# Chunk tables turned through the tensor engine, one-row keep table with a broadcast load, and numbered padding for the source index array

A Trainium2 kernel in raw Bass, reviewed for correctness before it was run.

## The reference

~~~python
import numpy as np
import jax
import jax.numpy as jnp
def _softmax(x, axis=-1):
    return jax.nn.softmax(x, axis=axis)
def _gelu(x):
    return jax.nn.gelu(x, approximate=True)
def _silu(x):
    return jax.nn.silu(x)
def _sigmoid(x):
    return jax.nn.sigmoid(x)
def _layernorm(x, axis=-1, eps=1e-05):
    m = jnp.mean(x, axis=axis, keepdims=True)
    v = jnp.var(x, axis=axis, keepdims=True)
    return (x - m) / jnp.sqrt(v + eps)
def _scatter_add(tgt, idx, src, axis=0):
    return tgt.at[idx].add(src)
def _segment_sum(src, seg, n):
    return jax.ops.segment_sum(src, seg, n)
kernel_name = 'mk_gnn_resnorm_d2_gnn_r8_248d2e'
def setup_inputs(seed: int=0):
    np.random.seed(seed)
    _w = jnp.asarray
    def _rec_inputs():
        import jax
        import jax.numpy as jnp
        _gk = jax.random.key(seed)
        x = -0.0003713 + 1 * jax.random.normal(jax.random.fold_in(_gk, 1), (6250, 256), jnp.float32)
        src = jax.random.randint(jax.random.fold_in(_gk, 2), (200000,), 0, 6250, jnp.int32)
        dst = jax.random.randint(jax.random.fold_in(_gk, 3), (200000,), 0, 6250, jnp.int32)
        _o = jnp.argsort(dst, stable=True)
        src = src[_o]
        dst = dst[_o]
        edge_type_6 = jax.random.randint(jax.random.fold_in(_gk, 12), (200000,), 0, 6, jnp.int32)
        edge_type_64 = jax.random.randint(jax.random.fold_in(_gk, 13), (200000,), 0, 64, jnp.int32)
        return (x, src, dst, edge_type_6, edge_type_64)
    x, src, dst, edge_type_6, edge_type_64 = _rec_inputs()
    def _L0_gnn_setup():
        import jax, jax.numpy as jnp
        import numpy as np
        N_NODES = 6250
        N_EDGES = 62500
        IN_DIM = 256
        HID = 64
        HEADS = 4
        N_REL = 64
        key = jax.random.key(seed)
        ks = jax.random.split(key, 16)
        s = 0.02
        return {'node_features': jax.random.normal(ks[0], (N_NODES, IN_DIM), jnp.float32), 'edge_index': jax.random.randint(ks[1], (2, N_EDGES), 0, N_NODES, jnp.int32), 'edge_relations': jax.random.randint(ks[2], (N_EDGES,), 0, N_REL, jnp.int32), 'query_emb': jax.random.normal(ks[3], (IN_DIM,), jnp.float32), 'Wq': jax.random.normal(ks[4], (IN_DIM, HID * HEADS), jnp.float32) * s, 'bq': jnp.zeros((HID * HEADS,), jnp.float32), 'Wk': jax.random.normal(ks[5], (IN_DIM, HID * HEADS), jnp.float32) * s, 'bk': jnp.zeros((HID * HEADS,), jnp.float32), 'Wv': jax.random.normal(ks[6], (IN_DIM, HID * HEADS), jnp.float32) * s, 'bv': jnp.zeros((HID * HEADS,), jnp.float32), 'rel_w': jax.random.normal(ks[7], (N_REL, HID), jnp.float32) * s, 'Wo': jax.random.normal(ks[8], (HID * HEADS, IN_DIM), jnp.float32) * s, 'bo': jnp.zeros((IN_DIM,), jnp.float32), 'gamma': jnp.ones((IN_DIM,), jnp.float32), 'beta': jnp.zeros((IN_DIM,), jnp.float32)}
    _L0_gnn_all = _L0_gnn_setup()
    _L0_gnn_in = {k: v for k, v in _L0_gnn_all.items() if k in ('query_emb', 'Wq', 'bq', 'Wk', 'bk', 'Wv', 'bv', 'rel_w', 'Wo', 'bo', 'gamma', 'beta')}
    del _L0_gnn_all
    def _L1_gnn_setup():
        import jax, jax.numpy as jnp
        import numpy as np
        N_NODES = 6250
        N_EDGES = 50000
        D_IN = 256
        D_OUT = 256
        N_REL = 6
        N_HEADS = 4
        key = jax.random.key(seed)
        ks = jax.random.split(key, 12)
        s_in = 1.0 / np.sqrt(D_IN)
        s_out = 1.0 / np.sqrt(D_OUT)
        return {'x': jax.random.normal(ks[0], (N_NODES, D_IN), dtype=jnp.float32), 'edge_index': jax.random.randint(ks[1], (2, N_EDGES), 0, N_NODES, dtype=jnp.int64), 'edge_types': jax.random.randint(ks[2], (N_EDGES,), 0, N_REL, dtype=jnp.int64), 'W': jax.random.uniform(ks[3], (N_REL, D_IN, D_OUT), jnp.float32, -s_in, s_in), 'b': jax.random.uniform(ks[4], (N_REL, D_OUT), jnp.float32, -s_in, s_in), 'in_proj_w': jax.random.uniform(ks[5], (3 * D_OUT, D_OUT), jnp.float32, -s_out, s_out), 'in_proj_b': jnp.zeros((3 * D_OUT,), jnp.float32), 'attn_out_w': jax.random.uniform(ks[6], (D_OUT, D_OUT), jnp.float32, -s_out, s_out), 'attn_out_b': jnp.zeros((D_OUT,), jnp.float32), 'proj_w': jax.random.uniform(ks[7], (D_OUT, D_OUT), jnp.float32, -s_out, s_out), 'proj_b': jax.random.uniform(ks[8], (D_OUT,), jnp.float32, -s_out, s_out)}
    _L1_gnn_all = _L1_gnn_setup()
    _L1_gnn_in = {k: v for k, v in _L1_gnn_all.items() if k in ('W', 'b', 'in_proj_w', 'in_proj_b', 'attn_out_w', 'attn_out_b', 'proj_w', 'proj_b')}
    del _L1_gnn_all
    return {'x': x, 'src': src, 'dst': dst, 'edge_type_6': edge_type_6, 'edge_type_64': edge_type_64, 'L0_gnn_query_emb': _L0_gnn_in['query_emb'], 'L0_gnn_Wq': _L0_gnn_in['Wq'], 'L0_gnn_bq': _L0_gnn_in['bq'], 'L0_gnn_Wk': _L0_gnn_in['Wk'], 'L0_gnn_bk': _L0_gnn_in['bk'], 'L0_gnn_Wv': _L0_gnn_in['Wv'], 'L0_gnn_bv': _L0_gnn_in['bv'], 'L0_gnn_rel_w': _L0_gnn_in['rel_w'], 'L0_gnn_Wo': _L0_gnn_in['Wo'], 'L0_gnn_bo': _L0_gnn_in['bo'], 'L0_gnn_gamma': _L0_gnn_in['gamma'], 'L0_gnn_beta': _L0_gnn_in['beta'], 'L1_gnn_W': _L1_gnn_in['W'], 'L1_gnn_b': _L1_gnn_in['b'], 'L1_gnn_in_proj_w': _L1_gnn_in['in_proj_w'], 'L1_gnn_in_proj_b': _L1_gnn_in['in_proj_b'], 'L1_gnn_attn_out_w': _L1_gnn_in['attn_out_w'], 'L1_gnn_attn_out_b': _L1_gnn_in['attn_out_b'], 'L1_gnn_proj_w': _L1_gnn_in['proj_w'], 'L1_gnn_proj_b': _L1_gnn_in['proj_b']}
def reference(x, src, dst, edge_type_6, edge_type_64, L0_gnn_query_emb, L0_gnn_Wq, L0_gnn_bq, L0_gnn_Wk, L0_gnn_bk, L0_gnn_Wv, L0_gnn_bv, L0_gnn_rel_w, L0_gnn_Wo, L0_gnn_bo, L0_gnn_gamma, L0_gnn_beta, L1_gnn_W, L1_gnn_b, L1_gnn_in_proj_w, L1_gnn_in_proj_b, L1_gnn_attn_out_w, L1_gnn_attn_out_b, L1_gnn_proj_w, L1_gnn_proj_b):
    import jax
    import jax.numpy as jnp
    def _L0_gnn_ref(node_features, edge_index, edge_relations, query_emb, Wq, bq, Wk, bk, Wv, bv, rel_w, Wo, bo, gamma, beta):
        import jax, jax.numpy as jnp
        import numpy as np
        N_NODES = 6250
        N_EDGES = 62500
        IN_DIM = 256
        HID = 64
        HEADS = 4
        N_REL = 64
        N = node_features.shape[0]
        D = rel_w.shape[1]
        H = Wq.shape[1] // D
        enh = node_features + 0.1 * query_emb[None, :]
        Q = (enh @ Wq + bq).reshape(N, H, D)
        K = (enh @ Wk + bk).reshape(N, H, D)
        V = (enh @ Wv + bv).reshape(N, H, D)
        src, dst = (edge_index[0], edge_index[1])
        rel = rel_w[edge_relations]
        mod_k = K[src] + 0.2 * rel[:, None, :]
        scores = jnp.einsum('ehd,ehd->eh', Q[dst], mod_k) / D ** 0.5
        seg_max = jax.ops.segment_max(scores, dst, num_segments=N)
        ex = jnp.exp(scores - seg_max[dst])
        denom = jax.ops.segment_sum(ex, dst, num_segments=N)
        w = ex / denom[dst]
        agg = jax.ops.segment_sum(w[:, :, None] * V[src], dst, num_segments=N)
        deg = jax.ops.segment_sum(jnp.ones((src.shape[0],), jnp.float32), dst, num_segments=N)
        msgs = jnp.where(deg[:, None, None] > 0, agg, V)
        out = msgs.reshape(N, H * D) @ Wo + bo
        x = out + node_features
        mu = jnp.mean(x, axis=-1, keepdims=True)
        var = jnp.var(x, axis=-1, keepdims=True)
        return (x - mu) / jnp.sqrt(var + 1e-05) * gamma + beta
    def _L1_gnn_ref(x, edge_index, edge_types, W, b, in_proj_w, in_proj_b, attn_out_w, attn_out_b, proj_w, proj_b):
        import jax, jax.numpy as jnp
        import numpy as np
        N_NODES = 6250
        N_EDGES = 50000
        D_IN = 256
        D_OUT = 256
        N_REL = 6
        N_HEADS = 4
        num_nodes = x.shape[0]
        hd = D_OUT // N_HEADS
        transformed = jnp.einsum('ni,rio->rno', x, W) + b[:, None, :]
        src, dst = (edge_index[0], edge_index[1])
        msgs = transformed[edge_types, src]
        agg = jnp.zeros((N_REL, num_nodes, D_OUT), x.dtype).at[edge_types, dst].add(msgs)
        s = jnp.transpose(agg, (1, 0, 2))
        qkv = s @ in_proj_w.T + in_proj_b
        q, k, v = jnp.split(qkv, 3, axis=-1)
        q = q.reshape(num_nodes, N_REL, N_HEADS, hd)
        k = k.reshape(num_nodes, N_REL, N_HEADS, hd)
        v = v.reshape(num_nodes, N_REL, N_HEADS, hd)
        scores = jnp.einsum('nrhd,nshd->nhrs', q, k) / np.sqrt(hd)
        probs = jax.nn.softmax(scores, axis=-1)
        attn = jnp.einsum('nhrs,nshd->nrhd', probs, v).reshape(num_nodes, N_REL, D_OUT)
        attended = attn @ attn_out_w.T + attn_out_b
        aggregated_output = attended.mean(axis=1)
        out = (aggregated_output + x[:, :D_OUT]) @ proj_w.T + proj_b
        return out
    edge_index = jnp.stack([src, dst])
    x = _layernorm(x + _L0_gnn_ref(x, edge_index, edge_type_64, L0_gnn_query_emb, L0_gnn_Wq, L0_gnn_bq, L0_gnn_Wk, L0_gnn_bk, L0_gnn_Wv, L0_gnn_bv, L0_gnn_rel_w, L0_gnn_Wo, L0_gnn_bo, L0_gnn_gamma, L0_gnn_beta), axis=-1)
    x = _layernorm(x + _L1_gnn_ref(x, edge_index, edge_type_6, L1_gnn_W, L1_gnn_b, L1_gnn_in_proj_w, L1_gnn_in_proj_b, L1_gnn_attn_out_w, L1_gnn_attn_out_b, L1_gnn_proj_w, L1_gnn_proj_b), axis=-1)
    return x
_drawn_inputs = setup_inputs
def setup_inputs(seed=0):
    import zlib
    import numpy as np
    out = dict(_drawn_inputs(seed))
    spreads = {'L0_gnn_bq': (0.0, 0.8),
     'L0_gnn_bk': (0.0, 2.0),
     'L0_gnn_bv': (0.0, 0.487),
     'L0_gnn_bo': (0.0, 0.279),
     'L0_gnn_gamma': (1.0, 0.2),
     'L0_gnn_beta': (0.0, 0.1),
     'L1_gnn_in_proj_b': (0.0, 0.283),
     'L1_gnn_attn_out_b': (0.0, 0.1)}
    factors = {'L0_gnn_query_emb': 8.0,
     'L0_gnn_Wq': 8.0,
     'L0_gnn_Wk': 8.0,
     'L0_gnn_Wv': 5.354,
     'L0_gnn_rel_w': 37.832,
     'L0_gnn_Wo': 2.891,
     'L1_gnn_b': 3.132}
    for name, (base, spread) in spreads.items():
        noise = np.random.default_rng([zlib.crc32(name.encode()), seed]).standard_normal(out[name].shape)
        drawn = base * np.exp(spread * noise) if base else spread * noise
        out[name] = jnp.asarray(drawn.astype(out[name].dtype))
    for name, factor in factors.items():
        out[name] = (out[name] * factor).astype(out[name].dtype)
    return out
~~~

## The kernel before

This version passed the check below.

Parts that the change does not touch are left out, as marked.

~~~python
from contextlib import ExitStack
import concourse.bass as bass
from concourse import mybir
ALU = mybir.AluOpType
ACT = mybir.ActivationFunctionType
AXX = mybir.AxisListType.X
F32 = mybir.dt.float32
BF16 = mybir.dt.bfloat16
I32 = mybir.dt.int32
U16 = mybir.dt.uint16
P = 128
N = 6250
E = 200000
D = 256
H = 4
HD = D // H
R6 = 6
R64 = 64
EPAD = 392 * 512
HEADS = -(-E // 512)
FAR = 1 << 20
BIG = float(2 ** 100)
EPS = 1e-5
NB = -(-N // P)
C0 = 128
WQ = 32
NQ = NB * P // WQ
K0 = -(-(E // C0 + NQ + 1) // 8) * 8
VP = 2 * HD + 1
KV = 2 * D
KVW = KV + 32
VAT, KAT = (15, 400), 144
RING = 16
WN = 21
WR = WN * R6
SBW = 12
UN = 250
NU = N // UN
NW = NU * SBW
IW = 304
C1 = 128
CHUNKS4 = 25
CHUNKS = SBW * CHUNKS4 // 4
K1 = NU * CHUNKS
RING1 = 25
ACCS = 8
CHUNKS_OF_ROWS = -(-(E // C1 + NU + 1) // 32) * 32
# ... lines 48 to 50 left out
class Scope:
# ... lines 52 to 56 left out
    def sb(self, name, shape, dt=F32):
        return self.ctx.enter_context(self.nc.sbuf_tensor(f"{self.tag}_{name}", shape, dt))
    def ps(self, name, shape, dt=F32):
        return self.ctx.enter_context(self.nc.psum_tensor(f"{self.tag}_{name}", shape, dt))
    def sem(self, name):
        if not self.give_back:
            return self.ctx.enter_context(self.nc.semaphore(f"{self.tag}_{name}"))
        self.sems.append(self.nc.alloc_semaphore(f"{self.tag}_{name}"))
# ... lines 65 to 68 left out
class Count:
    def __init__(self, sem):
        self.sem, self.n = sem, 0
    def up(self, ins):
        self.n += 1
        ins.then_inc(self.sem, 1)
# ... lines 75 to 77 left out
def prepare_phase(nc, a, t):
    with ExitStack() as ctx:
# ... lines 80 to 94 left out
        keycol = s.sb("keycol", [P, 1])
        rank = s.sb("rank", [P, 1])
        place = s.sb("place", [NU, NU])
        mine = s.sb("mine", [NU, NU, SBW])
        of_unit = s.sb("of_unit", [NU, 3, SBW])
        spread = s.sb("spread", [NU, NU, SBW])
        sorted_start = s.sb("sorted_start", [P, NW])
        base = s.sb("base", [P, NW + 1])
        pad_i = s.sb("pad_i", [2, EPAD - E], I32)
        heads_i = s.sb("heads_i", [1, HEADS], I32)
        heads_r = s.sb("heads_r", [1, HEADS])
        heads = s.sb("heads", [P, HEADS])
        junk = s.sb("junk", [P, 512])
        pcol_i = s.sb("pcol_i", [P, 1], I32)
        bounds = s.sb("bounds", [P, 2, GB1])
        cnt = s.sb("cnt", [P, 2, GB1])
        cnt2 = s.sb("cnt2", [P, 2, GB1])
        crow = s.sb("crow", [P, 2, GB1])
        crow_i = s.sb("crow_i", [P, 2, GB1], I32)
# ... lines 114 to 130 left out
        rows_i = s.sb("rows_i", [P, G0, 4, P], I32)
        rows_f = [s.sb(f"rows_f{i}", [P, 2, P]) for i in range(2)]
        ours = s.sb("ours", [P, NU])
        ours_end = s.sb("ours_end", [P, NU])
        ours_beg = s.sb("ours_beg", [P, NU])
        ours_edge = s.sb("ours_edge", [P, NU])
        ours_step = s.sb("ours_step", [P, NU])
        chunk_f = s.sb("chunk_f", [P, G1])
        chunk_i = s.sb("chunk_i", [P, G1], I32)
        chunk_slot = s.sb("chunk_slot", [P, G1], U16)
        chunk_landed = s.sb("chunk_landed", [P, G1], U16)
        edge_f = s.sb("edge_f", [P, G2])
        edge_i = s.sb("edge_i", [P, G2], I32)
        past_f = s.sb("past_f", [P, G2])
        uses_f = s.sb("uses_f", [P, G2])
        uses = s.sb("uses", [P, G2], U16)
        rows_b = s.sb("rows_b", [P, G0, 2, C0], BF16)
        rngrow = s.sb("rngrow", [P, G1 * P + 1])
        win = s.sb("win", [1, G0 * P])
        win_i = s.sb("win_i", [1, G0 * P], I32)
        rload_i = s.sb("rload_i", [1, G0 * P], I32)
        w = s.sb("w", [P, 2, 3 * D])
        bqcol = s.sb("bqcol", [P, 2])
        bq8 = s.sb("bq8", [P, 2])
        qcol = s.sb("qcol", [P, 2])
# ... lines 156 to 162 left out
        rt = [s.sb(f"rt{i}", [R64, 4, P]) for i in range(2)]
        p_b = s.ps("pb", [P, 512])
        p_rows = s.ps("prows", [P, 512])
        p_t = s.ps("pt", [P, 512])
        p_q = s.ps("pq", [P, 512])
        p_kv = [s.ps(f"pkv{i}", [P, 512]) for i in range(2)]
        p_r = [s.ps(f"pr{i}", [P, 512]) for i in range(2)]
        dst_padded = s.sem("dst_padded")
        arrays_padded = s.sem("arrays_padded")
        rel_ps = s.sem("rel_ps")
        rel_done = s.sem("rel_done")
        heads_in = s.sem("heads_in")
        iota_done = s.sem("iota_done")
        dve = Count(s.sem("dve_done"))
        pe = Count(s.sem("pe_done"))
        gathered = [s.sem(f"gathered{i}") for i in range(GB0 + GB1)]
        rows_in = [s.sem(f"rows_in{i}") for i in range(G0)]
        rows0_out = s.sem("rows0_out")
        tables_out = s.sem("tables_out")
# ... lines 182 to 195 left out
        W_LOADS = 6 + 1 + 1 + 2
        plan = {}
        GK = (G0, G1)
        GB = (GB0, GB1)
        NR = (NQ, NW)
        CS = (C0, C1)
# ... lines 202 to 215 left out
        with nc.Block() as block:
            @block.vector
            def _(eng):
                v = nc.vector
                def link(ins):
                    eng.wait_ge(dve.sem, dve.up(ins))
                    return dve.n
                taken = {"pe": 0}
                def product():
                    taken["pe"] += 1
                    eng.wait_ge(pe.sem, taken["pe"])
                def diagonals(d, of, g, n):
                    return link(v.tensor_tensor(diag[d][:, 0:n, :], t.ident[:, :].unsqueeze(1).to_broadcast([P, n, P]),
# ... lines 229 to 301 left out
                def first_of_rows():
                    link(v.scalar_tensor_tensor(edge_f[:, :], step[:, 0:G2], float(C1), edge_f[:, :],
                                                ALU.mult, ALU.add))
                    link(v.tensor_scalar(edge_f[:, :], edge_f[:, :], ours_edge[:, 0:1], float(E), ALU.add, ALU.min))
                    plan["edge"] = link(v.tensor_copy(edge_i[:, :], edge_f[:, :]))
                def last_uses(k):
                    link(v.tensor_scalar(junk[:, 0:NW], srow[:, 0:NW], past_f[:, k:k + 1], 0.0,
                                         ALU.subtract, ALU.min))
                    link(v.scalar_tensor_tensor(junk[:, 0:NW], tiles[:, 0:NW], -1.0, junk[:, 0:NW],
                                                ALU.mult, ALU.max, accum_out=uses_f[:, k:k + 1]))
                def chunk_lists():
                    link(v.tensor_scalar(uses[:, :], uses_f[:, :], -1.0, float(K1), ALU.mult, ALU.min))
                    link(v.tensor_tensor(chunk_f[:, :], chunk_f[:, :], step[:, 0:G1], ALU.add))
                    link(v.tensor_scalar(chunk_f[:, :], chunk_f[:, :], float(CHUNKS_OF_ROWS - 1), None, ALU.min))
                    link(v.tensor_copy(chunk_i[:, :], chunk_f[:, :]))
                    link(v.tensor_scalar(chunk_i[:, :], chunk_i[:, :], 31, None, ALU.bitwise_and))
                    link(v.tensor_copy(chunk_slot[:, :], chunk_i[:, :]))
                    plan["chunk_lists"] = link(v.tensor_scalar(chunk_landed[:, :], chunk_f[:, :], 1.0, None, ALU.add))
                def tile_counts(L):
                    nr, cs = NR[L], CS[L]
                    product()
                    link(v.tensor_copy(srow[:, 0:P * GB[L]], (p_b, p_rows)[L][:, 0:P * GB[L]]))
                    link(v.tensor_tensor(tiles[:, 0:nr], srow[:, 1:nr + 1], srow[:, 0:nr], ALU.subtract))
                    link(v.tensor_scalar(num_i[:, 0:nr], tiles[:, 0:nr], float(cs - 1), None, ALU.add))
                    link(v.tensor_scalar(shr_i[:, 0:nr], num_i[:, 0:nr], cs.bit_length() - 1, None,
                                         ALU.logical_shift_right))
                    link(v.tensor_scalar(tiles[:, 0:nr], shr_i[:, 0:nr], 1.0, None, ALU.max))
# ... lines 329 to 421 left out
                def make_rows(L, g):
                    rf = rows_f[g % 2]
                    of = rows_i[:, g % G0, :, :]
                    eng.wait_ge(rows_in[g % G0], 48 if L == 0 else 48 + 32 + (32 if g % G0 < G2 else 0) + 32 * (g // G0))
                    if L == 1:
                        if g < G2:
# ... lines 428 to 487 left out
                tile_counts(0)
                first_edges(0)
                visit_counts()
                sort_units()
                first_edges(1)
                row_bases(0)
                ranges(0)
                layer0_lists()
                all_rows(0)
                row_bases(1)
                ranges(1)
                layer1_lists()
                all_rows(1)
                link(v.tensor_copy(t.src_head[:, :], src1[:, 0:50]))
                link(v.tensor_copy(t.row_head[:, :], row1[:, 0:50]))
            @block.gpsimd
            def _(eng):
                eng.iota(pcol_i[:, :], [[0, 1]], base=0, channel_multiplier=1).then_inc(iota_done, 2)
                eng.iota(t.iota_i[:, :], [[1, IW]], base=0, channel_multiplier=0).then_inc(iota_done, 2)
                for par in range(2):
                    eng.memset(qs[par][:, :, :, :, :], 0.0).then_inc(setup, 1)
                eng.wait_ge(w_in, 16 * W_LOADS)
                tsc = nc.gpsimd.tensor_scalar
                tsc(qcol01[:, :], qcol[:, :], 0.1, None, ALU.mult).then_inc(setup, 1)
                tsc(bq8[:, :], bqcol[:, :], 0.125, None, ALU.mult).then_inc(setup, 1)
                eng.wait_ge(dst_padded, 32)
                for L in range(2):
                    eng.wait_ge(dve.sem, plan["crow", L])
                    for g in range(GB[L]):
                        eng.indirect_dma_start(
# ... lines 518 to 523 left out
                eng.memset(t.fresh0[:, 0:1], -2.0 * BIG).then_inc(iota_done, 1)
                eng.wait_ge(arrays_padded, 16 * 6)
                def fetch(g, k, name, at):
                    eng.indirect_dma_start(
                        out=rows_i[:, g % G0, k, :], out_offset=None,
                        in_=t.pads[name].rearrange("(r c) -> r c", c=1),
                        in_offset=bass.IndirectOffsetOnAxis(ap=at[:, g:g + 1], axis=0),
                    ).then_inc(rows_in[g % G0], 16)
                eng.wait_ge(dve.sem, plan["e0", 0])
                for g in range(G0):
                    for k, name in enumerate(("src", "dst", "edge_type_64")):
                        fetch(g, k, name, e0i[0])
                eng.wait_ge(dve.sem, plan["e0", 1])
                for g in range(G0):
                    eng.wait_ge(dve.sem, plan["read", 0, g])
                    fetch(g, 1, "dst", e0i[1])
                    fetch(g, 2, "edge_type_6", e0i[1])
                eng.wait_ge(dve.sem, plan["edge"])
                for g in range(G2):
                    fetch(g, 0, "src", edge_i)
                    fetch(g, 3, "edge_type_6", edge_i)
                for g in range(G0, G1):
                    eng.wait_ge(dve.sem, plan["read", 1, g - G0])
                    fetch(g, 1, "dst", e0i[1])
                    fetch(g, 2, "edge_type_6", e0i[1])
                eng.wait_ge(dve.sem, plan["rows_b"])
                for k in range(2):
                    eng.dma_start(t.rows0[k, :].rearrange("(g p e) -> p g e", p=P, e=C0),
                                  rows_b[:, :, k, :]).then_inc(rows0_out, 16)
                eng.wait_ge(dve.sem, plan["chunk_lists"])
                for k, of in enumerate((chunk_slot, chunk_landed, uses)):
                    eng.dma_start(t.tables1[7 + k].rearrange("o (k p) -> p (o k)", p=P), of[:, :],
                                  allow_slow_non_contiguous=True).then_inc(tables_out, 16)
                eng.wait_ge(dve.sem, plan["taken", 1, G1 - 1])
                for k, of in enumerate((src1, row1, keep, need, ends, slot)):
                    rows = P if k < 3 else 1
                    eng.dma_start(t.tables1[k][0:rows, :], of[0:rows, :]).then_inc(tables_out, 16)
                eng.dma_start(t.tables1[6][:, :], ubase[:, :, :].rearrange("p u e -> p (u e)")).then_inc(tables_out, 16)
            @block.tensor
            def _(eng):
                STARTS, SPREAD, RANGES, ROWS = (8, 9), 21, (36, 67), (45, 76)
                def of_tables(n):
                    for L in range(2):
                        if n == STARTS[L]:
                            eng.wait_ge(dve.sem, plan["starts", L])
                            summed(L, GB[L], (p_b, p_rows)[L])
                    if SPREAD <= n < SPREAD + 3:
                        eng.wait_ge(dve.sem, plan["spread", n - SPREAD])
                        pe.up(eng.matmul(p_b[:, 0:NW], t.ones[0:NU, :], spread[:, :, :].rearrange("p u x -> p (u x)"),
                                         start=True, stop=True))
                    for L in range(2):
                        at = n - RANGES[L]
                        if 0 <= at < len(batches(L)):
                            eng.wait_ge(dve.sem, plan["ranges", L, at])
                            if at:
                                eng.wait_ge(dve.sem, plan["range_taken", L, at - 1])
                            summed(at % 2, batches(L)[at][1])
                        at = n - ROWS[L]
                        if 0 <= at < GK[L]:
                            eng.wait_ge(dve.sem, plan["rows", L, at])
                            if at:
                                eng.wait_ge(dve.sem, plan["taken", L, at - 1])
                            for k in ((0,) if L == 0 else (0, 1)[at >= G2:]):
                                mm = eng.transpose(p_rows[:, P * k:P * k + P], rows_f[at % 2][:, k, :], t.ident[:, :])
                            pe.up(mm)
                def summed(d, many, to=p_b):
                    pe.up(eng.matmul(to[:, 0:P * many], t.ones[:, :], diag[d][:, 0:many, :].rearrange("p g c -> p (g c)"),
                                     start=True, stop=True))
                def turn(i):
                    par = i % 2
                    eng.wait_ge(x_in[par], (i // 2) * 16 + 16)
                    if i:
                        eng.wait_ge(enh_done, i * 2)
                    for k in range(2):
                        mm = eng.transpose(p_t[:, P * k:P * k + P], x[par][:, P * k:P * k + P], t.ident[:, :])
                    mm.then_inc(x_turned, 1)
                def tile(i):
# ... lines 601 to 620 left out
                    if i >= 2:
                        eng.wait_ge(rt_done, i - 1)
                    else:
                        eng.wait_ge(rel_done, 1)
                    for k in range(2):
                        mm = eng.matmul(
                            p_r[par][0:R64, :].rearrange("p (w h n) -> p w h n", w=4, h=H)[:, :, 2 * k:2 * k + 2, :],
                            rel[:, :], qs[par][:, :, k, :, :], start=True, stop=True)
                    mm.then_inc(r_ps, 1)
                assert ROWS[1] + G1 <= 2 * NB
                eng.wait_ge(dve.sem, plan["heads_r"])
                pe.up(eng.matmul(p_b[:, 0:HEADS], t.ones[0:1, :], heads_r[:, :], start=True, stop=True))
                eng.wait_ge(w_in, 16 * W_LOADS)
                eng.transpose(p_r[0][:, 0:R64], relr[:, :, :].rearrange("t e d -> t (e d)"), t.ident[0:R64, 0:R64]
                              ).then_inc(rel_ps, 1)
                eng.wait_ge(setup, 4)
                turn(0)
                for i in range(NB):
                    tile(i)
            @block.scalar
            def _(eng):
                act = nc.scalar.activation
                for k in range(2):
                    rows = slice(P * k, P * k + P)
                    eng.dma_start(w[:, k, 2 * D:3 * D], a["L0_gnn_Wq"][rows, :]).then_inc(w_in, 16)
                    eng.dma_start(w[:, k, P:P + D], a["L0_gnn_Wk"][rows, :]).then_inc(w_in, 16)
                    eng.dma_start(w[:, k, 0:2 * D].rearrange("p (b c) -> p b c", c=P)[:, 0:4:3, :],
                                  a["L0_gnn_Wv"][rows, :].rearrange("p (b c) -> p b c", c=P)).then_inc(w_in, 16)
                eng.dma_start(bqcol[:, :], a["L0_gnn_bq"].rearrange("(k p) -> p k", p=P),
                              allow_slow_non_contiguous=True).then_inc(w_in, 16)
                eng.dma_start(qcol[:, :], a["L0_gnn_query_emb"].rearrange("(k p) -> p k", p=P),
                              allow_slow_non_contiguous=True).then_inc(w_in, 16)
                for e in range(2):
                    eng.dma_start(relr[:, e, :], a["L0_gnn_rel_w"]).then_inc(w_in, 16)
                def enhance(i, par):
# ... lines 656 to 658 left out
                    for k in range(2):
                        act(enh[par][:, k, :], p_t[:, P * k:P * k + P], ACT.Identity, bias=qcol01[:, k:k + 1]
                            ).then_inc(enh_done, 1)
                def tile(i, par, first, rows):
                    eng.wait_ge(q_ps, i + 1)
                    if not first:
# ... lines 665 to 689 left out
            def _(eng):
                eng.dma_start(heads_i[:, :], a["dst"].rearrange("(o e) -> o e", o=1)[:, 0:E:512],
                              allow_slow_non_contiguous=True).then_inc(heads_in, 16)
                eng.dma_start(t.pads["dst"][0:E].rearrange("(p f) -> p f", p=160),
                              a["dst"].rearrange("(p f) -> p f", p=160)).then_inc(dst_padded, 16)
                eng.wait_ge(dve.sem, plan["pad0"])
                eng.dma_start(t.pads["dst"][E:EPAD].rearrange("(o e) -> o e", o=1), pad_i[0:1, :]
                              ).then_inc(dst_padded, 16)
                def pad_arrays():
                    for name in ("src", "edge_type_64", "edge_type_6"):
                        eng.dma_start(t.pads[name][0:E].rearrange("(p f) -> p f", p=160),
                                      a[name].rearrange("(p f) -> p f", p=160)).then_inc(arrays_padded, 16)
                        eng.dma_start(t.pads[name][E:EPAD].rearrange("(o e) -> o e", o=1), pad_i[1:2, :]
                                      ).then_inc(arrays_padded, 16)
                def load(i, par, first, rows):
                    if not first:
                        eng.wait_ge(x_turned, i - 1)
                    eng.dma_start(x[par][0:rows, :], a["x"][bass.ds(i * P, rows), :]).then_inc(x_in[par], 16)
                    if past(i, 2):
                        store(i - 2, par)
                def store(i, par):
                    eng.wait_ge(kv_done, i + 1)
                    eng.sem_inc(t.sp_on, 1)
# ... lines 713 to 736 left out
                eng.wait_ge(rows0_out, 32)
                eng.wait_ge(tables_out, 16 * 10)
def attend_phase(nc, a, t):
    with ExitStack() as ctx:
        s = Scope(nc, ctx, "at", give_back=True)
        CH = 4
        GN = K0 // CH
        U = 8
        VE = 2 * HD + 1
        BEHIND, OUT = 2, 12
        FLOOR = -float(2 ** 90)
# ... lines 748 to 806 left out
        with nc.Block() as block:
            @block.gpsimd
            def _(eng):
                def gather(u, j, m):
                    if not exists(u):
                        return
                    if j % 4 == 0:
                        eng.wait_ge(idx_set, m // 2 + 1 if isinstance(u, int) else (m - j // 2) // 2 + j // 4 + 1)
                        eng.sem_inc(t.pool_on, 1)
                    for c in range(CH):
# ... lines 817 to 829 left out
            def _(eng):
                eng.dma_start(bk[:, :], a["L0_gnn_bk"].rearrange("(k p) -> p k", p=P),
                              allow_slow_non_contiguous=True).then_inc(bk_in, 16)
                eng.sem_inc(stored, 1)
                def load(w, b, free):
# ... lines 835 to 862 left out
                def update_constants():
                    eng.dma_start(t.wo[:, :, :], a["L0_gnn_Wo"].rearrange("(k p) n -> p k n", p=P)).then_inc(t.uw_in, 16)
                    for dst, name in ((t.gamma, "gamma"), (t.beta, "beta"), (t.bo, "bo")):
                        eng.dma_start(dst[:, :], a[f"L0_gnn_{name}"].partition_broadcast(P)).then_inc(t.uw_in, 16)
                    for k in range(2):
                        eng.dma_start(t.wr[:, k, :].rearrange("p (r o) -> p r o", r=R6),
                                      a["L1_gnn_W"][:, P * k:P * k + P, :].rearrange("r p o -> p r o")
                                      ).then_inc(t.uw_in, 16)
                    eng.dma_start(t.bv[:, :], a["L0_gnn_bv"].rearrange("(k p) -> p k", p=P),
                                  allow_slow_non_contiguous=True).then_inc(t.uw_in, 16)
                    eng.dma_start(t.br[:, :], a["L1_gnn_b"].rearrange("r o -> (r o)").partition_broadcast(P)
                                  ).then_inc(t.uw_in, 16)
# ... lines 875 to 948 left out
            def _(eng):
                act = nc.scalar.activation
                def load_rows(n, b):
                    if past(n, 4):
                        eng.wait_ge(hot_done, (n - 3) * 2)
                    at = bass.ds(n * 2 * CH * C0, 2 * CH * C0)
                    eng.dma_start(row[b][0:R64, :], t.rows0[1, at].partition_broadcast(R64)).then_inc(row_in[b], 16)
                    eng.dma_start(row[b][R64:P, :], t.rows0[0, at].partition_broadcast(P - R64)).then_inc(row_in[b], 16)
                def take_keys(u, j):
                    eng.wait_ge(k_ps, u * 2 + 2)
                    act(kt[j % 2][:, 1, :, :].rearrange("p c e -> p (c e)"), p_k[1][:, :], ACT.Identity, bias=bk[:, 1:2]
                        ).then_inc(kt_high, 1)
                def queries(u, j):
# ... lines 962 to 968 left out
                    second = past(u, 1) and j % 2 == 0
                    eng.wait_ge(rec_in, held["loads"][1 if second else 0])
                    for c in range(CH):
                        o = CH * (j % 2) + c
# ... lines 973 to 1013 left out
            def _(eng):
# ... lines 1015 to 1079 left out
                for b in range(2):
                    set_rows(2 * b, b)
                v.tensor_scalar(half[:, :], t.col[:, 0:1], float(R64), float(-R64), ALU.is_ge, ALU.mult).then_inc(setup, 1)
                eng.wait_ge(setup, 1)
                v.tensor_tensor(col64[:, :], half[:, :], t.col[:, 0:1], ALU.add).then_inc(setup, 1)
# ... lines 1085 to 1105 left out
def update_phase(nc, a, t):
    with ExitStack() as ctx:
        s = Scope(nc, ctx, "up")
        R = 3
        MASS, VALUES = 3 * VP - 1, (2 * VP - 1, VP + HD)
# ... lines 1111 to 1156 left out
        TURN, TIMES, TAKE, STORE = 3, 4, 5, 6
# ... lines 1158 to 1165 left out
        with nc.Block() as block:
            @block.sync
            def _(eng):
# ... lines 1169 to 1173 left out
                def store(i, b):
                    eng.wait_ge(x1_done, i * 2 + 2)
                    eng.sem_inc(t.sp_on, 1)
                    eng.dma_start(t.x1[bass.ds(i * P, P), :], x1[b][:, :]).then_inc(x1_out[b], 16)
                def tile(i, b, k, rows):
                    if past(i, R):
                        eng.wait_ge(outer_step, (i - R) * 3 + 3)
# ... lines 1181 to 1185 left out
                    if past(i, R):
                        eng.dma_start(x[b][0:rows, :], a["x"][bass.ds(i * P, rows), :]).then_inc(x_in[b], 16)
                    eng.dma_start(sums[b][:, 0:H * VP], t.sums0[bass.ds(i * P, P), :]).then_inc(x_in[b], 16)
                    if past(i, R):
# ... lines 1190 to 1204 left out
            def _(eng):
                tt = nc.gpsimd.tensor_tensor
                def affine(i, b):
# ... lines 1208 to 1219 left out
                    tt(z2[b][:, :], yb[:, :], x[b][:, :], ALU.add).then_inc(outer_step, 1)
                def tile(i, b, k, rows):
                    eng.wait_ge(x_in[b], k * 48 + 48)
                    if past(i, R):
# ... lines 1224 to 1231 left out
            def _(eng):
                def turn_message(i, b):
# ... lines 1234 to 1238 left out
                    mm.then_inc(turned, 1)
                def tile(i, b, k, rows):
                    eng.wait_ge(msg_t_done, i * 2 + 2)
                    if past(i, R):
# ... lines 1243 to 1280 left out
            def _(eng):
                act = nc.scalar.activation
                def deviation(i, m, var, done):
                    eng.wait_ge(var, i * 2 + 2)
                    act(dev[:, m:m + 1], mv[:, m, 1:2], ACT.Sqrt, bias=eps[:, 0:1]).then_inc(done, 1)
                def tile(i, b, k, rows):
                    if past(i, 2):
                        deviation(i - 2, 1, var1, dev1)
# ... lines 1289 to 1313 left out
            def _(eng):
# ... lines 1315 to 1361 left out
                def norm(i, m, out, of, dev_done, done):
# ... lines 1363 to 1368 left out
                    v.tensor_scalar(out[:, :], of[:, :], mv[:, m, 0:1], rdev[:, m:m + 1], ALU.subtract,
                                    ALU.mult).then_inc(done, 1)
                def take_rows(j, b, uses, m):
                    eng.wait_ge(tx_ps, j * 3 + m + 1)
                    if m == 0 and past(j, R):
                        eng.wait_ge(tx_out[b], uses * 16)
                    v.tensor_tensor(tx[b][:, 512 * m:512 * m + 512], p_r[m][:, :], br[:, 512 * m:512 * m + 512],
                                    ALU.add).then_inc(tx_done, 1)
# ... lines 1377 to 1408 left out
                def slot_uses(i, k, b):
                    return k if b == 2 else k - 1
                def tile(i, b, k, rows):
                    if rows < P:
                        eng.wait_ge(outer_step, (i - R) * 3 + 3)
# ... lines 1414 to 1424 left out
def relate_mix_phase(nc, a, out, t):
    with ExitStack() as ctx:
        s = Scope(nc, ctx, "rm")
        SN = SBW * WN
        SR = SBW * WR
        QP = 4 * WR
        HH = SN // 2
        GT = H * WN
        AHEAD, WEIGH, GATHER, NODE = 4, 2, 3, 3
        LEAD = SBW + 8
        BANKS, XR, OR, AR, IR = 3, 32, 15, 25, 75
# ... lines 1436 to 1536 left out
        TURNS = {1: (0, 2, 0), 2: (0, 2, 1), 6: (1, 0, 0), 7: (1, 0, 1), 10: (1, 1, 0), 11: (1, 1, 1)}
        W_LOADS = 6
        TABLES = 10
        NV = NW
# ... lines 1541 to 1565 left out
        with nc.Block() as block:
            @block.sync
            def _(eng):
                for o, n, name in ((0, 6, "in_proj_w"), (6, 2, "attn_out_w"), (8, 2, "proj_w")):
                    eng.dma_start(wrow[:, o:o + n, :], a[f"L1_gnn_{name}"].rearrange("(k p) n -> p k n", p=P)
                                  ).then_inc(w_in, 16)
                eng.dma_start(qkv_b[:, :], a["L1_gnn_in_proj_b"].rearrange("(k p) -> p k", p=P),
                              allow_slow_non_contiguous=True).then_inc(w_in, 16)
                eng.dma_start(out_b[:, :], a["L1_gnn_attn_out_b"].rearrange("(k p) -> p k", p=P),
                              allow_slow_non_contiguous=True).then_inc(w_in, 16)
                eng.dma_start(proj_b[:, :], a["L1_gnn_proj_b"].partition_broadcast(P)).then_inc(w_in, 16)
                for j, of in enumerate((src, row, keep)):
                    eng.dma_start(of[:, :], t.tables1[j][:, :]).then_inc(tables_in, 16)
                eng.dma_start(need[:, 4:G1 * P // 5, 0], t.tables1[3][0:1, 0:G1 * P - 20:5],
                              allow_slow_non_contiguous=True).then_inc(tables_in, 16)
                eng.dma_start(need[:, :, 1], t.tables1[8][0:1, 4:G1 * P:5], allow_slow_non_contiguous=True
                              ).then_inc(tables_in, 16)
                eng.dma_start(place[:, :], t.tables1[7][:, :]).then_inc(tables_in, 16)
                eng.dma_start(uses[:, :], t.tables1[9][:, :]).then_inc(tables_in, 16)
                for j, of in enumerate((ends, slot, ubase)):
                    eng.dma_start(of[:, :], t.tables1[4 + j][:, :]).then_inc(tables_in, 16)
                eng.wait_ge(tables_in, 16 * TABLES)
                eng.sem_inc(stored, 1)
                def store(w, end, of):
                    eng.wait_ge(acc_done, end)
                    if past(w, 1):
                        eng.wait_ge(stored, w * 16 + 1)
                    eng.dma_start(t.agg[bass.ds(w * WR, WR), :], acc[:, bass.ds(of, 1), :].rearrange("p g c -> p (g c)")
# ... lines 1594 to 1608 left out
            def _(eng):
                eng.memset(one[:, :], 1.0).then_inc(made, 1)
                eng.wait_ge(made, 1)
                eng.affine_select(member0[:, :], one[:, :], [[-R6, WN]], ALU.is_ge, 0.0, base=0,
                                  channel_multiplier=1).then_inc(made, 1)
                eng.wait_ge(made, 2)
                eng.affine_select(member[:, :], member0[:, :], [[R6, WN]], ALU.is_ge, 0.0, base=R6 - 1,
                                  channel_multiplier=-1).then_inc(made, 1)
                for q in range(4):
                    eng.memset(gd[q][:, :, :], 0.0).then_inc(gd_zero, 1)
# ... lines 1619 to 1621 left out
                for j in range(CHUNKS_OF_ROWS // 4):
                    n = j - XR // 4
                    if n == 0:
                        eng.wait_ge(tables_in, 16 * TABLES)
                    if n >= 0 and n % 2 == 0:
                        last_use = nc.values_load_multi_w_load_instructions(
# ... lines 1628 to 1642 left out
            def _(eng):
# ... lines 1644 to 1651 left out
                eng.wait_ge(made, 3)
                eng.transpose(p_sc[0][0:WN, 0:WR], member[:, :], t.ident[0:WR, 0:WR]).then_inc(mask_ps, 1)
                eng.wait_ge(mask_step, 1)
                eng.matmul(p_sc[1][0:WR, 0:WR], member_t[:, :], member_t[:, :], start=True,
                           stop=True).then_inc(mask_ps, 1)
                eng.wait_ge(mask_step, 4)
                eng.wait_ge(wt_done, 10)
                eng.wait_ge(tables_in, 16 * TABLES)
                at = {}
                def places(k, todo):
# ... lines 1662 to 1725 left out
                def turn_shares(v):
                    eng.wait_ge(shr_done, v + 1)
                    eng.transpose(p_m[0:WR, 0:P], shr[:, :], t.ident[:, :]).then_inc(gt_ps, 1)
                def gather(v, i, x):
                    last = isinstance(v, int) and v + 1 >= NV
                    eng.wait_ge(gt_done, v + 1 if last else v + 2)
                    if last:
                        eng.wait_ge(u_done, v)
# ... lines 1734 to 1813 left out
            def _(eng):
# ... lines 1815 to 1878 left out
                def store(i):
                    first = first_nodes(i)
                    eng.wait_ge(y_done, i + 1)
                    for half in range(2):
                        rows = (HH, UN - HH)[half]
                        eng.dma_start(out[bass.ds(first[half], rows), :], y[0:rows, half, :]).then_inc(y_out, 16)
                def take_keeps(k, lo, hi):
                    if isinstance(k, int):
# ... lines 1887 to 1900 left out
                    for n in range(lo, hi):
                        o = 5 * n % AR
                        act(kp[:, o:o + 5], keep[:, bass.ds(k * CHUNKS + n * 5, 5)], ACT.Copy).then_inc(kept, 1)
                def relate_rows(k, r):
                    if not relating(k, r):
# ... lines 1906 to 1908 left out
                def turn(k, r, i, x):
# ... lines 1910 to 1939 left out
                    if x == NODE + 3 and past(i, 1):
                        deviations(i - 1)
                eng.wait_ge(tables_in, 16 * TABLES)
                eng.wait_ge(mask_step, 4)
                each(eng, turn)
# ... lines 1945 to 1953 left out
            def _(eng):
# ... lines 1955 to 2089 left out
                eng.wait_ge(acc_zero, 1)
                eng.wait_ge(tables_in, 16 * TABLES)
                eng.wait_ge(gd_zero, 4)
                each(eng, turn)
# ... lines 2094 to 2101 left out
def resnorm_gnn(nc, a, out):
    with ExitStack() as ctx:
        s = Scope(nc, ctx, "g")
        t = Tensors()
        t.pads = {n: nc.dram_tensor(f"pad_{n}", [EPAD], I32, kind="Internal").ap()
                  for n in ("src", "dst", "edge_type_6", "edge_type_64")}
        t.kv = nc.dram_tensor("kv_rows", [NB * P, KV], F32, kind="Internal").ap()
        t.rows0 = nc.dram_tensor("rows0", [2, G0 * P * C0], BF16, kind="Internal").ap()
        t.sums0 = nc.dram_tensor("sums0", [NQ * WQ, H * VP], F32, kind="Internal").ap()
        t.q0 = nc.dram_tensor("q0", [NQ * P, P], F32, kind="Internal").ap()
        t.r0 = nc.dram_tensor("r0", [NQ * R64, P], F32, kind="Internal").ap()
        t.tables1 = [nc.dram_tensor(f"tables1_{k}", [P if k < 3 else 1, width], dt, kind="Internal").ap()
                     for k, (dt, width) in enumerate(((I32, G2 * P), (F32, G1 * P), (F32, G1 * P), (U16, G1 * P),
                                                      (U16, NW), (I32, NW), (I32, 2 * NU),
                                                      (U16, G1 * P), (U16, G1 * P), (U16, G2 * P)))]
        t.x1 = nc.dram_tensor("x1_rows", [NB * P, D], F32, kind="Internal").ap()
        t.tx = nc.dram_tensor("tx_rows", [NB * P * R6, D], F32, kind="Internal").ap()
        t.agg = nc.dram_tensor("agg_rows", [NW * WR, D], F32, kind="Internal").ap()
        t.iota_i = s.sb("iota_i", [P, IW], I32)
        t.iota = s.sb("iota", [P, IW])
        t.col = s.sb("col", [P, 1])
        t.ident = s.sb("ident", [P, P])
        t.ident_b = s.sb("ident_b", [P, P], BF16)
        t.ones = s.sb("ones", [P, P])
# ... lines 2126 to 2152 left out
_INS = (["x", "src", "dst", "edge_type_6", "edge_type_64"] + [f"L0_gnn_{n}" for n in _L0] +
        [f"L1_gnn_{n}" for n in _L1])
def kernel(**inputs):
# ... lines 2156 to 2161 left out
    for name in _INS:
        arr = _np.ascontiguousarray(inputs[name])
        arrays[f"in_{name}_dram"] = arr
        aps[name] = nc.dram_tensor(f"in_{name}_dram", arr.shape, _mybir.dt.from_np(arr.dtype),
                                   kind="ExternalInput").ap()
    out = nc.dram_tensor("out_0_dram", (N, D), _mybir.dt.float32, kind="ExternalOutput").ap()
# ... lines 2168 to 2171 left out
~~~

## The change

The three per-chunk lists of layer 1 (ring slot, landed count, uses) used to leave SBUF by element-strided DMAs. They are now collected as fp32 in `lists_f`, transposed by one TensorE instruction into `p_b`, cast to U16 and stored as contiguous 128-element rows. The `keep` table is the same on every partition, so only one row goes to DRAM and it is broadcast on load. The padded tail of `src` is numbered 0..703 instead of holding one constant, so that gathers made for padding touch different rows.

~~~diff
--- before.py
+++ after.py
@@ -100,8 +100,9 @@
         spread = s.sb("spread", [NU, NU, SBW])
         sorted_start = s.sb("sorted_start", [P, NW])
         base = s.sb("base", [P, NW + 1])
         pad_i = s.sb("pad_i", [2, EPAD - E], I32)
+        pad_src = s.sb("pad_src", [1, EPAD - E], I32)
         heads_i = s.sb("heads_i", [1, HEADS], I32)
         heads_r = s.sb("heads_r", [1, HEADS])
         heads = s.sb("heads", [P, HEADS])
         junk = s.sb("junk", [P, 512])
@@ -136,15 +137,14 @@
         ours_edge = s.sb("ours_edge", [P, NU])
         ours_step = s.sb("ours_step", [P, NU])
         chunk_f = s.sb("chunk_f", [P, G1])
         chunk_i = s.sb("chunk_i", [P, G1], I32)
-        chunk_slot = s.sb("chunk_slot", [P, G1], U16)
-        chunk_landed = s.sb("chunk_landed", [P, G1], U16)
+        lists_f = s.sb("lists_f", [P, 3, G1])
+        lists = s.sb("lists", [3 * G1, P], U16)
         edge_f = s.sb("edge_f", [P, G2])
         edge_i = s.sb("edge_i", [P, G2], I32)
         past_f = s.sb("past_f", [P, G2])
         uses_f = s.sb("uses_f", [P, G2])
-        uses = s.sb("uses", [P, G2], U16)
         rows_b = s.sb("rows_b", [P, G0, 2, C0], BF16)
         rngrow = s.sb("rngrow", [P, G1 * P + 1])
         win = s.sb("win", [1, G0 * P])
         win_i = s.sb("win_i", [1, G0 * P], I32)
@@ -168,8 +168,9 @@
         p_kv = [s.ps(f"pkv{i}", [P, 512]) for i in range(2)]
         p_r = [s.ps(f"pr{i}", [P, 512]) for i in range(2)]
         dst_padded = s.sem("dst_padded")
         arrays_padded = s.sem("arrays_padded")
+        pad_numbered = s.sem("pad_numbered")
         rel_ps = s.sem("rel_ps")
         rel_done = s.sem("rel_done")
         heads_in = s.sem("heads_in")
         iota_done = s.sem("iota_done")
@@ -309,15 +310,19 @@
                                          ALU.subtract, ALU.min))
                     link(v.scalar_tensor_tensor(junk[:, 0:NW], tiles[:, 0:NW], -1.0, junk[:, 0:NW],
                                                 ALU.mult, ALU.max, accum_out=uses_f[:, k:k + 1]))
                 def chunk_lists():
-                    link(v.tensor_scalar(uses[:, :], uses_f[:, :], -1.0, float(K1), ALU.mult, ALU.min))
+                    link(v.memset(lists_f[:, 2, :], float(K1)))
+                    link(v.tensor_scalar(lists_f[:, 2, 0:G2], uses_f[:, :], -1.0, float(K1), ALU.mult, ALU.min))
                     link(v.tensor_tensor(chunk_f[:, :], chunk_f[:, :], step[:, 0:G1], ALU.add))
                     link(v.tensor_scalar(chunk_f[:, :], chunk_f[:, :], float(CHUNKS_OF_ROWS - 1), None, ALU.min))
                     link(v.tensor_copy(chunk_i[:, :], chunk_f[:, :]))
                     link(v.tensor_scalar(chunk_i[:, :], chunk_i[:, :], 31, None, ALU.bitwise_and))
-                    link(v.tensor_copy(chunk_slot[:, :], chunk_i[:, :]))
-                    plan["chunk_lists"] = link(v.tensor_scalar(chunk_landed[:, :], chunk_f[:, :], 1.0, None, ALU.add))
+                    link(v.tensor_copy(lists_f[:, 0, :], chunk_i[:, :]))
+                    plan["lists_f"] = link(v.tensor_scalar(lists_f[:, 1, :], chunk_f[:, :], 1.0, None, ALU.add))
+                def take_lists():
+                    product()
+                    plan["chunk_lists"] = link(v.tensor_copy(lists[:, :], p_b[0:3 * G1, 0:P]))
                 def tile_counts(L):
                     nr, cs = NR[L], CS[L]
                     product()
                     link(v.tensor_copy(srow[:, 0:P * GB[L]], (p_b, p_rows)[L][:, 0:P * GB[L]]))
@@ -493,8 +498,9 @@
                 row_bases(0)
                 ranges(0)
                 layer0_lists()
                 all_rows(0)
+                take_lists()
                 row_bases(1)
                 ranges(1)
                 layer1_lists()
                 all_rows(1)
@@ -503,8 +509,9 @@
             @block.gpsimd
             def _(eng):
                 eng.iota(pcol_i[:, :], [[0, 1]], base=0, channel_multiplier=1).then_inc(iota_done, 2)
                 eng.iota(t.iota_i[:, :], [[1, IW]], base=0, channel_multiplier=0).then_inc(iota_done, 2)
+                eng.iota(pad_src[:, :], [[1, EPAD - E]], base=0, channel_multiplier=0).then_inc(pad_numbered, 1)
                 for par in range(2):
                     eng.memset(qs[par][:, :, :, :, :], 0.0).then_inc(setup, 1)
                 eng.wait_ge(w_in, 16 * W_LOADS)
                 tsc = nc.gpsimd.tensor_scalar
@@ -550,19 +557,19 @@
                 for k in range(2):
                     eng.dma_start(t.rows0[k, :].rearrange("(g p e) -> p g e", p=P, e=C0),
                                   rows_b[:, :, k, :]).then_inc(rows0_out, 16)
                 eng.wait_ge(dve.sem, plan["chunk_lists"])
-                for k, of in enumerate((chunk_slot, chunk_landed, uses)):
-                    eng.dma_start(t.tables1[7 + k].rearrange("o (k p) -> p (o k)", p=P), of[:, :],
-                                  allow_slow_non_contiguous=True).then_inc(tables_out, 16)
+                for k in range(3):
+                    eng.dma_start(t.tables1[7 + k].rearrange("o (k p) -> (o k) p", p=P), lists[G1 * k:G1 * k + G1, :]
+                                  ).then_inc(tables_out, 16)
                 eng.wait_ge(dve.sem, plan["taken", 1, G1 - 1])
                 for k, of in enumerate((src1, row1, keep, need, ends, slot)):
-                    rows = P if k < 3 else 1
+                    rows = P if k < 2 else 1
                     eng.dma_start(t.tables1[k][0:rows, :], of[0:rows, :]).then_inc(tables_out, 16)
                 eng.dma_start(t.tables1[6][:, :], ubase[:, :, :].rearrange("p u e -> p (u e)")).then_inc(tables_out, 16)
             @block.tensor
             def _(eng):
-                STARTS, SPREAD, RANGES, ROWS = (8, 9), 21, (36, 67), (45, 76)
+                STARTS, SPREAD, RANGES, ROWS, LISTS = (8, 9), 21, (36, 67), (45, 76), 61
                 def of_tables(n):
                     for L in range(2):
                         if n == STARTS[L]:
                             eng.wait_ge(dve.sem, plan["starts", L])
@@ -585,8 +592,12 @@
                                 eng.wait_ge(dve.sem, plan["taken", L, at - 1])
                             for k in ((0,) if L == 0 else (0, 1)[at >= G2:]):
                                 mm = eng.transpose(p_rows[:, P * k:P * k + P], rows_f[at % 2][:, k, :], t.ident[:, :])
                             pe.up(mm)
+                    if n == LISTS:
+                        eng.wait_ge(dve.sem, plan["lists_f"])
+                        pe.up(eng.transpose(p_b[0:3 * G1, 0:P], lists_f[:, :, :].rearrange("p k g -> p (k g)"),
+                                            t.ident[:, :]))
                 def summed(d, many, to=p_b):
                     pe.up(eng.matmul(to[:, 0:P * many], t.ones[:, :], diag[d][:, 0:many, :].rearrange("p g c -> p (g c)"),
                                      start=True, stop=True))
                 def turn(i):
@@ -626,9 +637,9 @@
                         mm = eng.matmul(
                             p_r[par][0:R64, :].rearrange("p (w h n) -> p w h n", w=4, h=H)[:, :, 2 * k:2 * k + 2, :],
                             rel[:, :], qs[par][:, :, k, :, :], start=True, stop=True)
                     mm.then_inc(r_ps, 1)
-                assert ROWS[1] + G1 <= 2 * NB
+                assert ROWS[1] + G1 <= 2 * NB and ROWS[0] + G0 <= LISTS < RANGES[1]
                 eng.wait_ge(dve.sem, plan["heads_r"])
                 pe.up(eng.matmul(p_b[:, 0:HEADS], t.ones[0:1, :], heads_r[:, :], start=True, stop=True))
                 eng.wait_ge(w_in, 16 * W_LOADS)
                 eng.transpose(p_r[0][:, 0:R64], relr[:, :, :].rearrange("t e d -> t (e d)"), t.ident[0:R64, 0:R64]
@@ -695,13 +706,14 @@
                 eng.wait_ge(dve.sem, plan["pad0"])
                 eng.dma_start(t.pads["dst"][E:EPAD].rearrange("(o e) -> o e", o=1), pad_i[0:1, :]
                               ).then_inc(dst_padded, 16)
                 def pad_arrays():
+                    eng.wait_ge(pad_numbered, 1)
                     for name in ("src", "edge_type_64", "edge_type_6"):
                         eng.dma_start(t.pads[name][0:E].rearrange("(p f) -> p f", p=160),
                                       a[name].rearrange("(p f) -> p f", p=160)).then_inc(arrays_padded, 16)
-                        eng.dma_start(t.pads[name][E:EPAD].rearrange("(o e) -> o e", o=1), pad_i[1:2, :]
-                                      ).then_inc(arrays_padded, 16)
+                        eng.dma_start(t.pads[name][E:EPAD].rearrange("(o e) -> o e", o=1),
+                                      pad_src[:, :] if name == "src" else pad_i[1:2, :]).then_inc(arrays_padded, 16)
                 def load(i, par, first, rows):
                     if not first:
                         eng.wait_ge(x_turned, i - 1)
                     eng.dma_start(x[par][0:rows, :], a["x"][bass.ds(i * P, rows), :]).then_inc(x_in[par], 16)
@@ -1573,16 +1585,17 @@
                               allow_slow_non_contiguous=True).then_inc(w_in, 16)
                 eng.dma_start(out_b[:, :], a["L1_gnn_attn_out_b"].rearrange("(k p) -> p k", p=P),
                               allow_slow_non_contiguous=True).then_inc(w_in, 16)
                 eng.dma_start(proj_b[:, :], a["L1_gnn_proj_b"].partition_broadcast(P)).then_inc(w_in, 16)
-                for j, of in enumerate((src, row, keep)):
+                for j, of in enumerate((src, row)):
                     eng.dma_start(of[:, :], t.tables1[j][:, :]).then_inc(tables_in, 16)
+                eng.dma_start(keep[:, :], t.tables1[2][0, :].partition_broadcast(P)).then_inc(tables_in, 16)
                 eng.dma_start(need[:, 4:G1 * P // 5, 0], t.tables1[3][0:1, 0:G1 * P - 20:5],
                               allow_slow_non_contiguous=True).then_inc(tables_in, 16)
                 eng.dma_start(need[:, :, 1], t.tables1[8][0:1, 4:G1 * P:5], allow_slow_non_contiguous=True
                               ).then_inc(tables_in, 16)
                 eng.dma_start(place[:, :], t.tables1[7][:, :]).then_inc(tables_in, 16)
-                eng.dma_start(uses[:, :], t.tables1[9][:, :]).then_inc(tables_in, 16)
+                eng.dma_start(uses[:, :], t.tables1[9][:, 0:G2 * P]).then_inc(tables_in, 16)
                 for j, of in enumerate((ends, slot, ubase)):
                     eng.dma_start(of[:, :], t.tables1[4 + j][:, :]).then_inc(tables_in, 16)
                 eng.wait_ge(tables_in, 16 * TABLES)
                 eng.sem_inc(stored, 1)
@@ -2109,12 +2122,12 @@
         t.rows0 = nc.dram_tensor("rows0", [2, G0 * P * C0], BF16, kind="Internal").ap()
         t.sums0 = nc.dram_tensor("sums0", [NQ * WQ, H * VP], F32, kind="Internal").ap()
         t.q0 = nc.dram_tensor("q0", [NQ * P, P], F32, kind="Internal").ap()
         t.r0 = nc.dram_tensor("r0", [NQ * R64, P], F32, kind="Internal").ap()
-        t.tables1 = [nc.dram_tensor(f"tables1_{k}", [P if k < 3 else 1, width], dt, kind="Internal").ap()
+        t.tables1 = [nc.dram_tensor(f"tables1_{k}", [P if k < 2 else 1, width], dt, kind="Internal").ap()
                      for k, (dt, width) in enumerate(((I32, G2 * P), (F32, G1 * P), (F32, G1 * P), (U16, G1 * P),
                                                       (U16, NW), (I32, NW), (I32, 2 * NU),
-                                                      (U16, G1 * P), (U16, G1 * P), (U16, G2 * P)))]
+                                                      (U16, G1 * P), (U16, G1 * P), (U16, G1 * P)))]
         t.x1 = nc.dram_tensor("x1_rows", [NB * P, D], F32, kind="Internal").ap()
         t.tx = nc.dram_tensor("tx_rows", [NB * P * R6, D], F32, kind="Internal").ap()
         t.agg = nc.dram_tensor("agg_rows", [NW * WR, D], F32, kind="Internal").ap()
         t.iota_i = s.sb("iota_i", [P, IW], I32)
~~~

## The check

The check is the build for the chip, then a run in the instruction-level simulator with its race detector on. The run must end, and the outputs must be finite and agree with the reference within bounds. The ways it can end:

A. it passes
B. a data race: two accesses to the same memory (SBUF, PSUM or DRAM) that nothing orders, a PSUM bank conflict among them
C. a semaphore race: a wait that different increments can meet, or an increment or clear that is not ordered with a wait and can change what the wait sees
D. deadlock or hang: instructions wait on each other for ever, whether the build finds the cycle, the simulator stops, or the run times out
E. NaN or inf turns up in an output or on the way
F. wrong values: finite, but they differ from the reference by more than the check allows
G. a read of memory that was never written or still holds another tile's data, or an access out of bounds
H. the build refuses the kernel: no space, an operand or instruction that the hardware rules do not allow, or a check of the builder such as low-precision accumulation
I. the chip stops the program with an error

## The review, before the run

Sizes, taking the group counts as ceilings over 128: K0 = 1760, K1 = 1875, CHUNKS_OF_ROWS = 1600. This gives G0 = 14, G1 = 15, G2 = 13, so `lists_f` holds 45 columns and `lists` is [45, 128].

**PE/DVE product order (most at stake).** `product()` counts PE results in program order, so the new `pe.up` must sit at the same place on both sides. DVE runs `all_rows(0)`, `take_lists()`, `row_bases(1)`, `ranges(1)`. PE runs ROWS[0] at n = 45..58, LISTS at 61, then RANGES[1] from 67. The new assert checks 59 <= 61 < 67. One product is added on each side, in the same position.

**Bank `p_b`.** Its last earlier readers are the copies in `ranges(0)`. PE has already waited on `plan["rows", 0, 13]`, which DVE issues after `ranges(0)`, and `link` completes every DVE instruction before the next. The transpose therefore cannot overlap those reads. The next PE write, the first RANGES[1] batch, waits on `plan["ranges", 1, 0]`, which lies after the `take_lists` copy. The Trainium skill's PSUM page makes any two engines in one bank and quadrant a collision, and here every pair is ordered.

**`lists_f`.** The memset, the uses columns and the slot columns are all linked before the landed columns, whose count is `plan["lists_f"]`. PE waits for that count, and nothing in view writes `lists_f` afterwards. The memset covers columns 13 and 14 of the uses list, so the transpose moves no unwritten column.

**Least trusted place.** The call to `chunk_lists()` is not shown. If it sat in `layer1_lists` or `all_rows(1)`, DVE would block in `take_lists` while PE waited for a later DVE count, which is a deadlock. It reads `uses_f`, which `last_uses` fills from `srow` and `tiles` of layer 1. LISTS sits right after ROWS[0], which fits a call no later than `all_rows(0)`.

**Transpose shape.** The input is [128, 45], the identity [128, 128] and the output [45, 128] fp32 in one bank. Existing code transposes fp32 index rows the same way. The largest value is 1875, exact in fp32 and in U16.

**Table layout.** The old store put `of[p, k]` at k·128 + p. The new one puts `lists[15·list + g, p]` at g·128 + p, which is the same address. `tables1[9]` widened to 1920 and its reader takes `0:G2 * P`, so shapes match. The slices start at partitions 15 and 30, but they are DMA operands, not engine operands.

**`lists` to DMA.** GpSimd waits on `plan["chunk_lists"]`, now the count of the final copy. The earlier GpSimd wait on `plan["read", 1, 0]` is already later in DVE order, so this wait adds no cycle.

**Counts.** `tables_out` gets 3 + 6 + 1 = 10 increments of 16 against `16 * 10`. `tables_in` gets 2 + 1 + 2 + 1 + 1 + 3 = 10 against TABLES = 10. `arrays_padded` is still six.

**`keep`.** Row 0 is stored and `partition_broadcast(P)` restores [128, 1920]. This is right only if `keep` is uniform over partitions. It is used per chunk through `kp`, and `rngrow` appears to be filled from products with `t.ones`, which give every partition the same row. The computation itself is in omitted lines.

**`pad_src`.** The iota writes [1, 704] I32 and increments `pad_numbered` with no wait before it. `pad_arrays` waits for 1, so no cycle arises. Values 0..703 are valid node rows, and 703·6 plus a type stays inside the 37632 rows of `tx`. `dst` padding is unchanged, so padded edges should stay masked and contribute finite values times zero.

**Space.** About 3.2 KB more per partition, mostly `pad_src`, and one more semaphore. A rough sum of the visible prepare tensors leaves room in the roughly 208 KiB that the Trainium skill's SBUF page gives as usable.

Chances: A 0.81, B 0.03, C 0.01, D 0.05, E 0.01, F 0.04, G 0.01, H 0.03, I 0.01.

Forecast: A

## The result

The version passed the check. It also gave the right result on a Trainium2 chip.

## Which parts matter

Each of these was run through the same check:

- the change without its part at lines 630 to 703 (from `assert ROWS[1] + G1 <= 2 * NB`) of the kernel before: passed the check
- the change without its part at lines 1577 to 2116 (from `for j, of in enumerate((src, row, keep)):`) of the kernel before: was refused by the build ("AssertionError: in_.size() = 1920, out.size() = 1664 in_.shape = (15, 128), out.shape = (13, 128) /   line 2180, in kernel: resnorm_gnn(nc, aps, out) /   line 2150, in resnorm_gnn: prepare_phase(nc, a, t)")

## Why

**The order of PE results.** DVE takes TensorE results by count, in `product()`. The new result therefore has to stand at the same position on both engines. DVE runs `all_rows(0)`, then `take_lists()`, then `row_bases(1)` and `ranges(1)`.

On TensorE, ROWS[0] covers n = 45 to 58 for G0 = 14, `if n == LISTS` fires at 61, and RANGES[1] begins at 67. The sequences match. Had LISTS fallen inside 45..57, with `lists_f` complete by then, one DVE row step would have counted the list transpose as its own product and read `p_rows` too early (not run).

The run without lines 630 to 703 also dropped the strengthened assert, and it passed. The assert thus only guards the constants; with LISTS at 61 it changes nothing. That run did not move LISTS, so the guard itself was not exercised.

**Bank `p_b`.** The wait on `plan["lists_f"]` need not order the transpose after the `p_b` copies in `ranges(0)`, because the call to `chunk_lists()` may come before them. The order comes from TensorE's earlier wait `plan["rows", 0, 13]`. DVE reaches that count inside `all_rows(0)`, after `ranges(0)`, and `link` waits for each DVE instruction.

On the far side, the first RANGES[1] write waits on `plan["ranges", 1, 0]`, which DVE reaches after the copy in `take_lists()`. With LISTS below RANGES[0] and the DVE order unchanged, the list transpose would no longer stand at the same position on both engines (not run).

**Where `chunk_lists()` is called.** In DVE order it must precede `take_lists()`. If it came after, DVE would stand in `product()` waiting for the transpose. TensorE would stand at LISTS waiting for a DVE count that lies behind that `product()`. The pass excludes this, although the call is among the omitted lines.

**Layout and width of the lists.** The old store put `of[p, k]` at k·128 + p. The new one puts partition G1·list + g of `lists`, column p, at g·128 + p, which is the same address. All three lists now have G1 = 15 rows, while the uses list had G2 = 13.

The change therefore fills the last two uses columns with `v.memset(lists_f[:, 2, :], float(K1))`, widens `tables1[9]` to `G1 * P`, and reads back only `0:G2 * P`. The run without lines 1577 to 2116 decides this point for the width of the target: the build refused it with "in_.shape = (15, 128), out.shape = (13, 128)". It stopped in `prepare_phase`, so it says nothing of the `keep` load in the same part.

Without the memset, the two columns would have been transposed unwritten (not run).

**Numbers.** Slots are at most 31, landed counts at most 1600 and uses at most 1875. All are exact in fp32 and fit U16.

**Counts.** `tables_out` still gets 3 + 6 + 1 = 10 increments of 16 against `16 * 10`. `tables_in` gets 2 + 1 + 2 + 1 + 1 + 3 = 10 against TABLES = 10. Splitting `keep` out of the loop kept the total.

**Padding.** `pad_src` is written by one iota and read after `eng.wait_ge(pad_numbered, 1)`; nothing precedes the iota that waits on that DMA. The run without lines 630 to 703 restored the constant padding of `src` and passed. The numbering is therefore not needed for the right result.

**Not settled.** The row uniformity of `keep` is computed in omitted lines; the pass supports it, but no line in view proves it. No run tested `LISTS` elsewhere, the memset removed, or the speed of either form.

## On a chip

The Trainium skill's PSUM page says the hardware does not stall when two engines meet in one bank and quadrant but raises an error, so the waits around the new `p_b` transpose have to hold under real timing as well. The chip run gave the right result, so it showed no sign of such a collision. Whether the contiguous stores and the numbered padding save time was not measured in any run shown.

## The review in hindsight

The forecast was right. The step that decided it was "`product()` counts PE results in program order", followed by the counts 45..58, 61 and 67 on one side and the DVE call order on the other.

The layout step also stood up. The refused run names shapes (15, 128) and (13, 128), the values the review had worked out for G1 and G2, and shows that the widened `tables1[9]` was required.

The `p_b` argument correctly used the `plan["rows", 0, 13]` wait and did not lean on `plan["lists_f"]`, which would not have been enough if `chunk_lists()` ran before `ranges(0)`.

Two points were left as likelihoods: the place of the `chunk_lists()` call and the uniformity of `keep`. Both depend on omitted lines and were marked as such. On padding, the review argued that the new numbers are valid rows and that "padded edges should stay masked"; the run with constant `src` padding passed too, so the result did not depend on the new numbers.

## What to carry to other kernels

When a result is added to a stream that another engine consumes by count, list both engines' orders with real trip numbers and check that the new item has the same position in each. For a shared PSUM bank, find the wait that covers the last reader before and the first writer after; it may not be the wait written beside the new instruction. When lists of different lengths are packed to one width, check the fill of the extra columns, the width of the target and the slice of the reader together; here the build refused the kernel when target and reader were left at the old width.
